# A change to a kernel

A Trainium2 kernel in raw Bass. Each change is traced through the code before it is run; then its result is given, and at the end why.

## The inputs

From the reference program:

~~~python
kernel_name = 'mk_sandwich_d1_jaxref_r4_b61a87'
_drawn_inputs = setup_inputs
def setup_inputs(seed: int=0):
    np.random.seed(seed)
    _w = jnp.asarray
    def _L0_attn_setup():
        import jax, jax.numpy as jnp
        import numpy as np
        N_IN = 256
        KSIZE = 31
        PAD_L = 30
        HEADS = 16
        key = jax.random.key(seed)
        k1, k2 = jax.random.split(key)
        B, T, C = (2, 512, N_IN)
        x = jax.random.normal(k1, (B, T, C), dtype=jnp.float32)
        w_lin = jax.random.normal(k2, (HEADS * KSIZE, C), dtype=jnp.float32) * (1.0 / np.sqrt(C))
        return {'x': x, 'w_lin': w_lin}
    _L0_attn_in = _L0_attn_setup()
    def _L0_ffn_setup():
        import jax, jax.numpy as jnp
        import numpy as np
        HIDDEN = 256
        MOE_FF = 128
        SHARED_FF = 704
        NUM_EXPERTS = 16
        TOP_K = 2
        NORM_TOPK = True
        key = jax.random.key(seed)
        ks = jax.random.split(key, 8)
        s = 0.02
        return {'layer_input': jax.random.normal(ks[0], (1, 512, HIDDEN), dtype=jnp.float32), 'gate_w': jax.random.normal(ks[1], (NUM_EXPERTS, HIDDEN), dtype=jnp.float32) * s, 'w_gate_up': jax.random.normal(ks[2], (NUM_EXPERTS, HIDDEN, 2 * MOE_FF), dtype=jnp.float32) * s, 'w_down': jax.random.normal(ks[3], (NUM_EXPERTS, MOE_FF, HIDDEN), dtype=jnp.float32) * s, 'shared_w_gate': jax.random.normal(ks[4], (SHARED_FF, HIDDEN), dtype=jnp.float32) * s, 'shared_w_up': jax.random.normal(ks[5], (SHARED_FF, HIDDEN), dtype=jnp.float32) * s, 'shared_w_down': jax.random.normal(ks[6], (HIDDEN, SHARED_FF), dtype=jnp.float32) * s, 'shared_gate_w': jax.random.normal(ks[7], (1, HIDDEN), dtype=jnp.float32) * s}
    _L0_ffn_in = _L0_ffn_setup()
    _d = {'L0_attn_x': _L0_attn_in['x'], 'L0_attn_w_lin': _L0_attn_in['w_lin'], 'L0_ffn_gate_w': _L0_ffn_in['gate_w'], 'L0_ffn_w_gate_up': _L0_ffn_in['w_gate_up'], 'L0_ffn_w_down': _L0_ffn_in['w_down'], 'L0_ffn_shared_w_gate': _L0_ffn_in['shared_w_gate'], 'L0_ffn_shared_w_up': _L0_ffn_in['shared_w_up'], 'L0_ffn_shared_w_down': _L0_ffn_in['shared_w_down'], 'L0_ffn_shared_gate_w': _L0_ffn_in['shared_gate_w']}
    _x0 = _d['L0_attn_x']
    _d['L0_attn_x'] = jax.random.normal(jax.random.fold_in(jax.random.key(seed), 1), (4, 2048, 256), dtype=_x0.dtype)
    del _x0
    return _d
def setup_inputs(seed=0):
    import zlib
    import numpy as np
    out = dict(_drawn_inputs(seed))
    spreads = {}
    factors = {}
    for name, (base, spread) in spreads.items():
        noise = np.random.default_rng([zlib.crc32(name.encode()), seed]).standard_normal(out[name].shape)
        drawn = base * np.exp(spread * noise) if base else spread * noise
        out[name] = jnp.asarray(drawn.astype(out[name].dtype))
    for name, factor in factors.items():
        out[name] = (out[name] * factor).astype(out[name].dtype)
    return out
~~~

## The kernel

This version passes the check below. Parts that the changes do not touch are left out, as marked.

~~~python
from contextlib import ExitStack
import concourse.bass as bass
from concourse import mybir
F32 = mybir.dt.float32
F32R = mybir.dt.float32r
U32 = mybir.dt.uint32
I32 = mybir.dt.int32
ALU = mybir.AluOpType
ACT = mybir.ActivationFunctionType
AX = mybir.AxisListType
P = 128
BATCH, SEQ, C = 4, 2048, 256
T = BATCH * SEQ
HEADS, KS, HC = 16, 31, 16
CC = C // P
J = 32
HALVES = 2
NB = T // J // HALVES
NBB = SEQ // J
HS, NG = 4, 4
SLOT_C = C // HS
MW = SLOT_C + HS
CB = 8
NCH = NB // CB
NT = T // P
FF, E, MF = 704, 16, 128
FT = 6
FL = FF - (FT - 1) * P
GW = 18
TOPK = 2
# ... lines 31 to 37 left out
def build_program(nc, x, xp, wd, gw, wsh, wdn, we, out):
# ... lines 39 to 46 left out
    with ExitStack() as ctx:
        def sb(name, shape, dt=F32):
            return ctx.enter_context(nc.sbuf_tensor(name, shape, dt))
# ... lines 50 to 53 left out
        logits = sb("logits", [P, NT, GW])
# ... lines 55 to 59 left out
        pb = [ctx.enter_context(nc.psum_tensor(f"bank{i}", [P, 512], F32)) for i in range(8)]
        top = TopTwo(nc, logits, sb, ctx.enter_context(nc.semaphore("top_step")))
        attention(nc, x, xp, wd, gw, xn_d, yn_d, ynt_d, x2_d, ident, ones, neg_half, eps, logits, top, pb)
# ... lines 63 to 67 left out
        routing(nc, logits, slots, share, shgate, block_expert, no_row, xg_d, cleared, sems, yt, ynt_d, ident, ones,
                wsh, wdn, split, top, pb)
        with ExitStack() as inner:
            eh = inner.enter_context(nc.sbuf_tensor("eh", [P, E, 3 * C], F32R))
            el = inner.enter_context(nc.sbuf_tensor("el", [P, E, 3 * C], F32R))
            shared_and_scatter(nc, sems, we, split, eh, el, yt, ynt_d, yn_d, xg_d, first_d, slots, shgate, sh_d, cleared, pb)
            experts(nc, sems, eh, el, yt, ynt_d, first_d, xg_d, yg_d, ident, ones, block_expert, pb)
        shared_and_combine(nc, sems, split, yt, first_d, ynt_d, x2_d, yg_d, sh_d, ones, neg_half, eps, slots, share, shgate, out, pb)
class TopTwo:
    EARLY = NT - 8
    def __init__(self, nc, logits, sb, s_step):
        self.nc, self.logits, self.s_step, self.steps = nc, logits, s_step, 0
# ... lines 80 to 83 left out
    def done(self, ve, ins):
        self.steps += 1
        ins.then_inc(self.s_step, 1)
# ... lines 87 to 89 left out
        return t[:, :, None].to_broadcast([P, n, E])
    def find(self, ve, lo, hi, pick, rest):
        v, n = self.nc.vector, hi - lo
        lg = self.logits[:, lo:hi, 0:E]
        rv = self.rev[:, None, :].to_broadcast([P, n, E])
        for k in range(TOPK):
            src = lg if k == 0 else rest[:]
            best, which = self.best[:, k, lo:hi], self.which[:, k, lo:hi]
            self.done(ve, v.tensor_reduce(best, src, AX.X, ALU.max))
            self.done(ve, v.tensor_tensor(pick[:], src, self.over_experts(best, n), ALU.is_equal))
            self.done(ve, v.tensor_tensor(pick[:], pick[:], rv, ALU.mult))
            self.done(ve, v.tensor_reduce(which, pick[:], AX.X, ALU.max))
            if k == 0:
                self.done(ve, v.tensor_tensor(pick[:], rv, self.over_experts(which, n), ALU.is_equal))
                self.done(ve, v.scalar_tensor_tensor(rest[:], pick[:], -3e38, lg, ALU.mult, ALU.add))
def skewed(eng, count, *work):
    lead, lag = max(0, *(o for o, _ in work)), max(0, *(-o for o, _ in work))
    def step(i, q):
        for offset, f in work:
            if not isinstance(i, int) or 0 <= i + offset < count:
                f(i + offset, (q + offset) % 2)
    U = 4 if count - lead - lag >= 8 else 2
    turns = (count - lead - lag) // U
    for i in range(-lead, lag):
        step(i, i % 2)
    with eng.Fori(0, turns) as k:
        for u in range(U):
            step(k * U + (lag + u), (lag + u) % 2)
    for i in range(lag + U * turns, count + lag):
        step(i, i % 2)
def attention(nc, x, xp, wd, gw, xn_d, yn_d, ynt_d, x2_d, ident, ones, neg_half, eps, logits, top, pb):
    x_blk = xp.rearrange("(h u) (b j) c -> h (u b) j c", h=HALVES, j=J)
    x_nat = x.rearrange("a (n p) c -> (a n) p c", p=P)
    NPR = J // 2
    with ExitStack() as ctx:
        def sb(name, shape, dt=F32):
            return ctx.enter_context(nc.sbuf_tensor(name, shape, dt))
        def sem(name):
            return ctx.enter_context(nc.semaphore(name))
        wraw = sb("wraw", [P, CC, 2 * J, HEADS])
        wh = sb("wh", [P, CC, 2 * J, HEADS], F32R)
        wl = sb("wl", [P, CC, 2 * J, HEADS], F32R)
        xt = sb("xt", [P, 2, 2, C])
        xn = sb("xn", [P, 2, 2, C])
        st = sb("st", [P, 2, 2, 6])
        mv = sb("mv", [P, 2, 2, 2])
        rstd = sb("rstd", [P, 2, 2])
        shift = sb("shift", [P, 2, 2])
        xth = sb("xth", [P, 2, 2, C], F32R)
        xtl = sb("xtl", [P, 2, 2, C], F32R)
        mx = sb("mx", [P, 2, 2, HEADS])
        ew = sb("ew", [P, 2, 2, NG, HS, J])
        probs = sb("probs", [P, NB, NG, J])
        xbd = sb("xbd", [P, 2, CB + 1, MW, NG])
        am = sb("am", [P, 2, NG, CB, 2, J])
        mask = sb("mask", [P, 2, J])
        xr = sb("xr", [P, 2, 2, C])
        rs = sb("rs", [P, 2, HEADS])
        av = sb("av", [P, 2, 2, C])
        st2 = sb("st2", [P, 2, 2, 6])
        mv2 = sb("mv2", [P, 2, 4, 2])
        rstd2 = sb("rstd2", [P, 2, 4])
        shift2 = sb("shift2", [P, 2, 4])
        x2 = sb("x2", [P, 2, 2, C])
        st3 = sb("st3", [P, 2, 2, 6])
        yn = sb("yn", [P, 2, 2, C])
        ynt = sb("ynt", [P, 2, 2, CC, P])
        gws = sb("gws", [P, CC, GW])
        pick = sb("a_pick", [P, top.EARLY, E])
        rest = sb("a_rest", [P, top.EARLY, E])
        zero = sb("zero", [P, C])
        names = """ve_passed sp_passed w_in0 w_in1 w_hi w_lo zeros consts ident_ok places_ok gw_in padded
            x_in0 x_in1 st_ok mv_ok var_ok dev_ok norm_ok xn_ok xn_out0 xn_out1
            psx_full xth_ok xtl_ok psl_full mx_ok sub_ok exp_ok pse_full probs_ok
            xs_in0 xs_in1 am_ok pso_full rs_ok av_ok st2_ok mv2_ok var2_ok dev2_ok norm2_ok
            z_ok xr_in0 xr_in1 x2_ok st3_ok mv3_ok yn_ok psy_full ynt_ok psg_full lg_ok
            x2_out0 x2_out1 yn_out0 yn_out1 ynt_out0 ynt_out1""".split()
        s = {n: sem(n) for n in names}
        block = ctx.enter_context(nc.Block())
        psx, psl, pse = (pb[0][:, 0:C], pb[0][:, C:2 * C]), (pb[2:4], pb[4:6]), (pb[1], pb[6])
# ... lines 170 to 175 stand in the diff
            for j in range(2):
                taps_step(0, NPR + j)
                product_step(0, j - 2)
            for i in range(NCH - 3):
                product_step(0, i)
            for i in range(NCH - 3, NCH + 7):
                product_step(0, i)
                taps_step(1, i - NCH - 1)
            for i in range(6, NPR):
                taps_step(1, i)
            for j in range(2):
                taps_step(1, NPR + j)
                product_step(1, j - 2)
            for i in range(NCH + 7):
                product_step(1, i)
        def at(h, i, f):
            if 0 <= i < 16:
                f(h * 16 + i)
        @block.sync
        def _(sp):
            def load_x(n):
                sp.wait_ge(s["xn_ok"], n * 2 + 2)
                sp.dma_start(xt[:, n % 2], x_blk[n // NPR, :, bass.ds(n % NPR * 2, 2), :]).then_inc(s[f"x_in{n % 2}"], 16)
            def store_xn(n):
                sp.wait_ge(s["xn_ok"], n * 2 + 6)
                for u in range(2):
                    sp.dma_start(xn_d[n // NPR * 2 + u, 1:, bass.ds(n % NPR * 2, 2), :],
                                 xn[64 * u:64 * u + 64, n % 2]).then_inc(s[f"xn_out{n % 2}"], 16)
            def load_xs(n):
                q = n % 2
                if n == 0:
                    wait_apart(sp, s["sp_passed"], s["padded"], 64)
                    wait_apart(sp, s["sp_passed"], s["places_ok"], PLACES)
                if n % NCH == 0:
                    for k in range(2):
                        wait_apart(sp, s["sp_passed"], s[f"xn_out{k}"], (n // NCH + 1) * (NPR * 16))
                sp.wait_ge(s["pso_full"], n + 1)
                start = n // NCH * (2 * (NBB + 1)) + n % NCH * CB + n % NCH // (NCH // 2)
                for k in range(HS):
                    sp.dma_start(xbd[32 * k:32 * k + 32, q, :, HC * k:HC * k + HC, :].rearrange("p b r g -> p b (r g)"),
                                 xn_rows[bass.ds(start, CB + 1), :, k * SLOT_C:(k + 1) * SLOT_C].rearrange("b j c -> j b c")
                                 ).then_inc(s[f"xs_in{q}"], 16)
            def load_xr(n):
                sp.wait_ge(s["x2_ok"], n * 2 + 2)
                sp.dma_start(xr[:, n % 2], x_nat[bass.ds(n * 2, 2)].rearrange("t p c -> p t c")).then_inc(s[f"xr_in{n % 2}"], 16)
            def store_x2(n):
                sp.wait_ge(s["x2_ok"], n * 2 + 6)
                sp.dma_start(x2_d[bass.ds(n * 2, 2)].rearrange("t p c -> p t c"), x2[:, n % 2]).then_inc(s[f"x2_out{n % 2}"], 16)
            def store_yn(n):
                sp.wait_ge(s["yn_ok"], n * 2 + 6)
                sp.dma_start(yn_d[bass.ds(n * 2, 2)].rearrange("t p c -> p t c"), yn[:, n % 2]).then_inc(s[f"yn_out{n % 2}"], 16)
            def store_ynt(n):
                sp.wait_ge(s["ynt_ok"], n * 2 + 2)
                sp.dma_start(ynt_d[bass.ds(n * 2, 2)].rearrange("n p c t -> p n c t"), ynt[:, n % 2]).then_inc(s[f"ynt_out{n % 2}"], 16)
            def taps_step(h, i):
                at(h, i + 4, load_x)
                at(h, i + 2, store_xn)
                if h == 0 and i == 0:
                    sp.dma_start(gws[:], gw).then_inc(s["gw_in"], 16)
                    sp.wait_ge(s["zeros"], 1)
                    for a in range(BATCH):
                        sp.dma_start(xn_d[a, 0], zero[0:J, 0:C]).then_inc(s["padded"], 16)
            def product_step(h, i):
                at(h, i + 2, load_xs)
                at(h, i, load_xr)
                at(h, i - 2, store_x2)
                at(h, i - 4, store_yn)
                at(h, i - 5, store_ynt)
            flow(taps_step, product_step)
            for q in range(2):
                for name in ("x2_out", "yn_out", "ynt_out"):
                    sp.wait_ge(s[f"{name}{q}"], HALVES * NCH * 8)
        @block.gpsimd
        def _(po):
            nc.gpsimd.memset(zero[:], 0.0).then_inc(s["zeros"], 1)
            nc.gpsimd.memset(neg_half[:], -0.5).then_inc(s["consts"], 1)
            nc.gpsimd.memset(eps[:], EPS).then_inc(s["consts"], 1)
            nc.gpsimd.memset(ident[:], 0.0).then_inc(s["consts"], 1)
            po.wait_ge(s["zeros"], 1)
            po.wait_ge(s["consts"], 3)
# ... lines 256 to 292 left out
            def scales23(h, i):
                if i < NCH:
                    po.wait_ge(s["mv2_ok"], (h * NCH + i) * 2 + 2)
                if i >= 2:
                    po.wait_ge(s["mv3_ok"], (h * NCH + i - 2) * 2 + 2)
                scales(h * (NCH + 2) + i, i % 2, mv2, rstd2, shift2, 2, 0 if i < NCH else 2, 4 if i >= 2 else 2)
# ... lines 299 to 307 left out
            def taps_step(h, i):
                at(h, i + 3, scales1)
                if h == 0:
                    places(i)
            def product_step(h, i):
                at(h, i - 2, residual)
                if 0 <= i - 1 < NCH + 2:
# ... lines 315 to 318 left out
        def _(ve):
            for name, credit in (("xtl_ok", 2), ("sub_ok", 4), ("av_ok", 4)):
                ve.sem_inc(s[name], credit)
            def spread(n):
# ... lines 323 to 328 left out
                for u in range(2):
# ... lines 330 to 332 left out
                    nc.vector.tensor_tensor(
                        ew[:, q, u].rearrange("p g k r -> p k g r"),
                        psl[q][u][:].rearrange("p (r k g) -> p k g r", k=HS, g=NG),
                        mx[:, q, u].rearrange("p (k g) -> p k g", k=HS)[:, :, :, None].to_broadcast([P, HS, NG, J]),
# ... lines 337 to 350 left out
            def masked(n):
                h, i, q = n // NCH, n % NCH, n % 2
# ... lines 353 to 357 left out
                for g in range(NG):
# ... lines 359 to 362 left out
            def divided(n):
                q = n % 2
                for t in range(2):
                    m = n * 2 + t
                    pv = pso[q][t][:, 0:NG * MW].rearrange("p (g w) -> p g w", g=NG)
                    ve.wait_ge(s["pso_full"], n + 3)
                    nc.vector.reciprocal(rs[:, t].rearrange("p (k g) -> p g k", g=NG),
                                         pv[:, :, SLOT_C:MW]).then_inc(s["rs_ok"], 1)
                    ve.wait_ge(s["rs_ok"], m + 1)
                    nc.vector.tensor_tensor(
                        av[:, q, t].rearrange("p (k g r) -> p g k r", k=HS, g=NG),
                        pv[:, :, 0:SLOT_C].rearrange("p g (k r) -> p g k r", k=HS),
                        rs[:, t].rearrange("p (k g) -> p g k", g=NG)[:, :, :, None].to_broadcast([P, NG, HS, HC]),
                        ALU.mult).then_inc(s["av_ok"], 1)
                for t in range(2):
                    m = n * 2 + t
                    ve.wait_ge(s["av_ok"], m + 5)
                    nc.vector.bn_stats(st2[:, q, t], av[:, q, t]).then_inc(s["st2_ok"], 1)
                for t in range(2):
                    m = n * 2 + t
                    wait_apart(ve, s["ve_passed"], s["st2_ok"], m + 1)
                    nc.vector.bn_aggr(mv2[:, q, t], st2[:, q, t]).then_inc(s["mv2_ok"], 1)
            def moments3(n):
                ve.wait_ge(s["norm2_ok"], n // NCH * (NCH + 2) + n % NCH + 1)
                for t in range(2):
                    ve.wait_ge(s["x2_ok"], n * 2 + t + 5)
                    nc.vector.bn_stats(st3[:, n % 2, t], x2[:, n % 2, t]).then_inc(s["st3_ok"], 1)
                for t in range(2):
                    wait_apart(ve, s["ve_passed"], s["st3_ok"], n * 2 + t + 1)
                    nc.vector.bn_aggr(mv2[:, n % 2, 2 + t], st3[:, n % 2, t]).then_inc(s["mv3_ok"], 1)
            def taps_step(h, i):
                at(h, i - 1, spread)
                at(h, i + 1, low)
                at(h, i + 3, moments)
                if h == 0 and i == -2:
                    for c in range(CC):
                        ve.wait_ge(s["w_hi"], c + 1)
                        nc.vector.tensor_tensor(wl[:, c], wraw[:, c], wh[:, c].bitcast(F32), ALU.subtract).then_inc(s["w_lo"], 1)
            def product_step(h, i):
                at(h, i + 1, masked)
                at(h, i - 1, divided)
                at(h, i - 2, moments3)
            flow(taps_step, product_step)
            top.done(ve, nc.vector.tensor_copy(top.rev[:], top.iota[:]))
            ve.wait_ge(s["lg_ok"], top.EARLY + 2)
            top.find(ve, 0, top.EARLY, pick, rest)
        @block.scalar
        def _(act):
            for c in range(CC):
                act.dma_start(wraw[:, c], wd[:, c]).then_inc(s[f"w_in{c}"], 16)
            act.preload_act_table(ACT.Exp)
            for name, credit in (("xn_ok", 4), ("yn_ok", 4), ("lg_ok", 2)):
                act.sem_inc(s[name], credit)
            def weights_high(c):
                act.wait_ge(s[f"w_in{c}"], 16)
                nc.scalar.activation(wh[:, c], wraw[:, c], ACT.Copy).then_inc(s["w_hi"], 1)
            def normal(n):
                q = n % 2
                act.wait_ge(s["norm_ok"], n + 1)
                if n > 1:
                    act.wait_ge(s[f"xn_out{q}"], n // 2 * 32)
                for u in range(2):
                    nc.scalar.activation(xn[:, q, u], xt[:, q, u], ACT.Identity,
                                         scale=rstd[:, q, u:u + 1], bias=shift[:, q, u:u + 1]).then_inc(s["xn_ok"], 1)
            def high(n):
                for u in range(2):
                    m = n * 2 + u
                    act.wait_ge(s["psx_full"], n * 2 + 2)
                    act.wait_ge(s["psl_full"], m + 1)
                    nc.scalar.activation(xth[:, n % 2, u], psx[u], ACT.Copy).then_inc(s["xth_ok"], 1)
            def exps(n):
                for u in range(2):
                    act.wait_ge(s["sub_ok"], n * 2 + u + 5)
                    nc.scalar.activation(ew[:, n % 2, u], ew[:, n % 2, u], ACT.Exp).then_inc(s["exp_ok"], 1)
            def keep(n):
                if n == NPR:
                    act.wait_ge(s["am_ok"], NCH * NG)
                for u in range(2):
                    act.wait_ge(s["pse_full"], n * 2 + u + 5)
                    nc.scalar.activation(probs[:, :, :, bass.ds(n % NPR * 2 + u, 1)].rearrange("p b g j -> p g b j"),
                                         pse[u][:].rearrange("p (g b j) -> p g b j", g=NG, j=1),
                                         ACT.Copy).then_inc(s["probs_ok"], 1)
            def put_logits(n):
# ... lines 446 to 452 stand in the diff
                for t in range(2):
                    nc.scalar.activation(av[:, q, t], av[:, q, t], ACT.Identity, scale=rstd2[:, q, t:t + 1],
                                         bias=shift2[:, q, t:t + 1]).then_inc(s["z_ok"], 1)
            def normal2(n):
                q = n % 2
                act.wait_ge(s["norm2_ok"], n // NCH * (NCH + 2) + n % NCH + 3)
                if n > 1:
                    act.wait_ge(s[f"yn_out{q}"], n // 2 * 16)
                for t in range(2):
                    nc.scalar.activation(yn[:, q, t], x2[:, q, t], ACT.Identity, scale=rstd2[:, q, 2 + t:3 + t],
                                         bias=shift2[:, q, 2 + t:3 + t]).then_inc(s["yn_ok"], 1)
            def turned(n):
                q = n % 2
                if n > 1:
                    act.wait_ge(s[f"ynt_out{q}"], n // 2 * 16)
                for t in range(2):
                    act.wait_ge(s["psy_full"], n * 2 + 2)
                    nc.scalar.activation(ynt[:, q, t], psy[t].rearrange("p (c t) -> p c t", c=CC), ACT.Copy
                                         ).then_inc(s["ynt_ok"], 1)
            def taps_step(h, i):
                at(h, i - 2, keep)
                at(h, i + 1, high)
                at(h, i - 1, exps)
                if h == 0 and i == -2:
                    weights_high(0)
                at(h, i + 2, normal)
# ... lines 479 to 487 stand in the diff
        def _(pe):
            for name, credit in (("psl_full", 4), ("pse_full", 4), ("pso_full", 2)):
                pe.sem_inc(s[name], credit)
            pe.wait_ge(s["ident_ok"], 1)
            def turn_x(n):
                if n == NPR:
                    pe.wait_ge(s["av_ok"], (NCH - 1) * 2 + 4)
                for u in range(2):
                    m = n * 2 + u
                    pe.wait_ge(s["xn_ok"], m + 5)
                    pe.wait_ge(s["xtl_ok"], n * 2 + 2)
                    for c in range(CC):
                        ins = nc.tensor.transpose(psx[u][:, c * P:(c + 1) * P], xn[:, n % 2, u, c * P:(c + 1) * P], ident[:])
                    ins.then_inc(s["psx_full"], 1)
            def taps(n):
                q = n % 2
                if n == NPR:
                    pe.wait_ge(s["av_ok"], NCH * 2 + 4)
                for u in range(2):
                    m = n * 2 + u
                    pe.wait_ge(s["xtl_ok"], m + 3)
                    pe.wait_ge(s["sub_ok"], m + 1)
                    k = 0
                    for c in range(CC):
                        if n == 0:
                            pe.wait_ge(s["w_lo"], c + 1)
                        for a, w in ((xth, wh), (xth, wl), (xtl, wh)):
                            ins = nc.tensor.matmul(psl[q][u][:], a[:, q, u, c * P:(c + 1) * P],
                                                   w[:, c, bass.ds(31 - (n % NPR * 2 + u), J), :],
                                                   start=(k == 0), stop=(k == 5))
                            k += 1
                    ins.then_inc(s["psl_full"], 1)
            def turn_e(n):
                for u in range(2):
                    pe.wait_ge(s["exp_ok"], n * 2 + u + 1)
                    for g in range(NG):
                        ins = nc.tensor.transpose(pse[u][:, g * P:(g + 1) * P],
                                                  ew[:, n % 2, u, g].rearrange("p k r -> p (k r)"), ident[:])
                    ins.then_inc(s["pse_full"], 1)
            def products(n, t):
                q = n % 2
                pe.wait_ge(s[f"xs_in{q}"], (n // 2 + 1) * 16 * HS)
                pe.wait_ge(s["av_ok"], n * 2 + t + 1)
                for g in range(NG):
                    pe.wait_ge(s["am_ok"], n * NG + g + 1)
                    for side in range(2):
                        for b in range(CB // 2):
                            e = t * (CB // 2) + b
                            ins = nc.tensor.matmul(pso[q][t][J * b:J * b + J, g * MW:(g + 1) * MW],
                                                   am[:, q, g, e, side], xbd[:, q, e + side, :, g],
                                                   start=(g == 0 and side == 0), stop=(g == NG - 1 and side == 1),
                                                   skip_group_check=True)
                if t == 1:
                    ins.then_inc(s["pso_full"], 1)
            def turn_yn(n):
# ... lines 543 to 549 stand in the diff
            def router(n):
# ... lines 551 to 559 stand in the diff
                at(h, i - 2, turn_e)
# ... lines 561 to 570 stand in the diff
        def sb(name, shape, dt=F32):
            return ctx.enter_context(nc.sbuf_tensor(name, shape, dt))
        def sem(name):
            return ctx.enter_context(nc.semaphore(name))
        NBK = NBLK + 1
        rev, best = top.rev, top.best
        pick = sb("pick", [P, NT - top.EARLY, E])
        rest = sb("rest", [P, NT - top.EARLY, E])
        hot = sb("hot", [P, TOPK, NT, E])
        below = sb("below", [P, P])
        below_r = sb("below_r", [P, P], F32R)
        ones_r = sb("ones_r", [P, P], F32R)
        NBT = -(-NBK // P)
        blk_i = sb("blk_i", [P, NBT], I32)
        blk = sb("blk", [P, NBT])
        both = sb("both", [P, NT, E], F32R)
        gap = sb("gap", [P, NT])
        den = sb("den", [P, NT])
        zs = sb("zs", [P, NT])
        cs = sb("cs", [P, E, NT])
        ones_l = sb("ones_l", [P, E, NT])
        upto = sb("upto", [P, E, NT])
        edge = sb("edge", [P, E + 1])
        cnt = sb("cnt", [P, E])
        nblk = sb("nblk", [P, E])
        cblk = sb("cblk", [P, E])
        base = sb("base", [P, E])
        pos = sb("pos", [P, NT, E])
        at = sb("at", [P, TOPK, NT, E])
        slot_f = sb("slot_f", [P, TOPK, NT])
        passed = sb("passed_b", [P, NBT, E])
        bcol = sb("bcol", [P, NBT])
        clear_f = sb("clear_f", [1, E + 1])
        clear_i = sb("clear_i", [1, E + 1], I32)
        has = sb("has", [1, E])
        last = sb("last", [1, E])
        s_clear = sem("r_clear")
        gh, gl, dh, dl = split
        graw = sb("graw", [P, CC, 2 * FF])
        draw = sb("draw", [P, FT, C])
        s_w_in, s_split = sem("r_w_in"), sem("r_split")
        s_turn = sem("r_turn")
        s_iota, s_below, s_gap, s_exp, s_hot, s_sums = (
            sem(n) for n in "r_iota r_below r_gap r_exp r_hot r_sums".split())
        block = ctx.enter_context(nc.Block())
        def clear(eng, which):
            eng.wait_ge(s_clear, 2)
            rows = xg_d.rearrange("(b p) c -> b p c", p=P)
            for e in which:
                b = eng.value_load(clear_i[0:1, e:e + 1], min_val=0, max_val=SPARE + E - 1 if e < E else SPARE - E)
                n = 1 if e < E else E
                eng.dma_start(rows[bass.ds(b, n)].rearrange("b p c -> p b c"), no_row[:, None, :].to_broadcast([P, n, C])
                              ).then_inc(cleared, 16)
        @block.sync
        def _(sp):
            sp.dma_start(graw[:], wsh).then_inc(s_w_in, 16)
            sp.dma_start(draw[:], wdn).then_inc(s_w_in, 16)
            for n in range(2):
                load_turned(sp, sems, yt, ynt_d, n, n)
            clear(sp, range(E // 2))
        @block.gpsimd
        def _(po):
            nc.gpsimd.memset(no_row[:], 0.0).then_inc(s_clear, 1)
            nc.gpsimd.iota(blk_i[:], pattern=[[P, NBT]], base=0, channel_multiplier=1).then_inc(s_iota, 1)
            nc.gpsimd.memset(below[:], 1.0).then_inc(s_below, 1)
            nc.gpsimd.memset(ones_l[:], 1.0).then_inc(s_iota, 1)
            po.wait_ge(s_below, 1)
            nc.gpsimd.affine_select(out=below[:], in_=below[:], compare_op=ALU.is_gt, fill=0.0, base=0,
                                    pattern=[[1, P]], channel_multiplier=-1).then_inc(s_below, 1)
            po.wait_ge(s_split, 2)
            nc.gpsimd.tensor_tensor(gl[:], graw[:], gh[:].bitcast(F32), ALU.subtract)
            nc.gpsimd.tensor_tensor(dl[:], draw[:], dh[:].bitcast(F32), ALU.subtract)
        @block.scalar
        def _(act):
            act.preload_act_table(ACT.Exp)
            nc.scalar.activation(ones_r[:], ones[:], ACT.Copy)
            act.wait_ge(s_below, 2)
            nc.scalar.activation(below_r[:], below[:], ACT.Copy).then_inc(s_below, 1)
            act.wait_ge(s_gap, 1)
            nc.scalar.activation(gap[:], gap[:], ACT.Exp).then_inc(s_exp, 1)
            nc.scalar.activation(zs[:], logits[:, :, E], ACT.Exp, scale=-1.0).then_inc(s_exp, 1)
            act.wait_ge(s_w_in, 32)
            nc.scalar.activation(gh[:], graw[:], ACT.Copy).then_inc(s_split, 1)
            nc.scalar.activation(dh[:], draw[:], ACT.Copy).then_inc(s_split, 1)
            clear(act, range(E // 2, E + 1))
        @block.tensor
        def _(pe):
# ... lines 658 to 660 left out
            for k in range(2):
                nc.tensor.matmul(pb[k][:], below_r[:], hb[:, 512 * k:512 * k + 512], start=True, stop=True).then_inc(s_sums, 1)
            for k in range(2):
                nc.tensor.matmul(pb[2 + k][:], ones_r[:], hb[:, 512 * k:512 * k + 512], start=True, stop=True).then_inc(s_sums, 1)
            pe.wait_ge(s_turn, 1)
            for k in range(NBT):
                ins = nc.tensor.matmul(pb[4][0:1, k * P:(k + 1) * P], bcol[:, k:k + 1], ident[:], start=True, stop=True)
            ins.then_inc(s_turn, 1)
        @block.vector
        def _(ve):
            def done(ins):
                top.done(ve, ins)
# ... lines 673 to 691 left out
            for k in range(2):
                done(v.tensor_copy(cs[:, :, half * k:half * k + half],
                                   pb[2 + k][:].rearrange("p (t e) -> p e t", e=E)))
# ... lines 695 to 713 left out
            for k in range(2):
                done(v.tensor_tensor(pos[:, half * k:half * k + half], pb[k][:].rearrange("p (t e) -> p t e", e=E),
                                     upto[:, :, half * k:half * k + half].rearrange("p e t -> p t e"), ALU.add))
            for k in range(TOPK):
                done(v.tensor_tensor(at[:, k], hot[:, k], pos[:], ALU.mult))
                done(v.tensor_reduce(slot_f[:, k], at[:, k], AX.X, ALU.add))
# ... lines 720 to 725 left out
            done(v.tensor_copy(block_expert[:, 0:NBK], pb[4][0:1, 0:NBK]))
# ... lines 727 to 731 left out
class Shared:
    SEMS = "yt_in0 yt_in1 yh_ok yl_ok gu_full sg_ok hf_ok hh_ok hl_ok dn_full so_ok".split()
    def __init__(self, ctx, nc, name, sems, base, split, yt, ynt_d, shgate, so, pb):
        def sb(n, shape, dt=F32):
            return ctx.enter_context(nc.sbuf_tensor(name + n, shape, dt))
        self.nc, self.base, self.ynt_d, self.shgate, self.so, self.pb = nc, base, ynt_d, shgate, so, pb
# ... lines 738 to 759 left out
    def split_high(self, act, i, q):
        act.wait_ge(self.s[f"yt_in{q}"], (self.base + i - q) * 8 + 16)
        self.nc.scalar.activation(self.yh[:, q].rearrange("p c (t n) -> p t c n", t=4), self.yt[:, q], ACT.Copy
                                  ).then_inc(self.s["yh_ok"], 1)
    def silu(self, act, i, q, m):
        f, k, g = self.size(m), m % 2, (m + FT * q) % 4
        act.wait_ge(self.s["gu_full"], (self.base + i) * FT + m + 1)
        self.nc.scalar.activation(self.sg[0:f, k], self.pb[2 * k][0:f, :], ACT.Silu).then_inc(self.s["sg_ok"], 1)
        act.wait_ge(self.s["hf_ok"], (self.base + i) * FT + m + 3)
        self.nc.scalar.activation(self.hh[0:f, g], self.hf[0:f, k], ACT.Copy).then_inc(self.s["hh_ok"], 1)
    def leave(self, act, i, q):
        n = self.base + i
        act.wait_ge(self.s["dn_full"], n + 1)
        for t in range(4):
            self.nc.scalar.activation(self.so[:, t:t + 1], self.pb[4 + 2 * q + t // 2][:, None, (t % 2) * C:(t % 2 + 1) * C], ACT.Copy,
# ... lines 775 to 783 left out
    def gated(self, ve, i, q, m):
        f, k = self.size(m), m % 2
        ve.wait_ge(self.s["sg_ok"], (self.base + i) * FT + m + 1)
        up = self.pb[2 * k + 1][:] if m < FT - 1 else self.pb[2 * k][FL:2 * FL, :]
# ... lines 788 to 793 left out
    def gate_up(self, pe, i, q, m):
# ... lines 795 to 798 left out
        for half in range(2 if m < FT - 1 else 1):
            col = (2 * m + half) * P
            j = 0
            for c in range(CC):
                for w, y in ((self.gh, self.yh), (self.gh, self.yl), (self.gl, self.yh)):
                    ins = self.nc.tensor.matmul(self.pb[2 * k + half][:], w[:, c, col:col + P], y[:, q, c, :],
                                                start=(j == 0), stop=(j == 5))
                    j += 1
        ins.then_inc(self.s["gu_full"], 1)
    def down(self, pe, i, q, m):
        g, f = (m + FT * q) % 4, self.size(m)
        pe.wait_ge(self.s["hl_ok"], (self.base + i) * FT + m + 1)
        for t in range(4):
            o = self.pb[4 + 2 * q + t // 2][:, (t % 2) * C:(t % 2 + 1) * C]
            for j, (a, w) in enumerate(((self.hh, self.dh), (self.hh, self.dl), (self.hl, self.dh))):
                ins = self.nc.tensor.matmul(o, a[0:f, g, t * P:(t + 1) * P], w[0:f, m, :],
                                            start=(m == 0 and t % 2 == 0 and j == 0), stop=(m == FT - 1 and j == 2),
                                            skip_group_check=True)
        if m == FT - 1:
            ins.then_inc(self.s["dn_full"], 1)
    def products(self, pe):
        def chunk(i, q, first=False, last=False):
            if first:
                self.gate_up(pe, i, q, 0)
                self.gate_up(pe, i, q, 1)
            for m in range(FT):
                if m + 2 < FT:
                    self.gate_up(pe, i, q, m + 2)
                elif not last:
                    self.gate_up(pe, i + 1, 1 - q, m + 2 - FT)
                self.down(pe, i, q, m)
        self.chunks(pe, chunk)
def shared_and_scatter(nc, sems, we, split, eh, el, yt, ynt_d, yn_d, xg_d, first_d, slots, shgate, sh_d, cleared, pb):
    with ExitStack() as ctx:
# ... lines 833 to 840 left out
        sh = Shared(ctx, nc, "s_", sems, 0, split, yt, ynt_d, shgate, so, pb)
# ... lines 842 to 880 left out
        def _(act):
            act.preload_act_table(ACT.Silu)
            def chunk(i, q, first=False, last=False):
                if first:
                    sh.split_high(act, i, q)
                for m in range(FT):
# ... lines 887 to 892 left out
                    if m in (3, 4):
                        act.wait_ge(s[f"e_in{m - 3}"], i * 16 + 16)
                        nc.scalar.activation(eh[:, bass.ds(i * EPC + m - 3, 1)], eraw[:, m - 3:m - 2], ACT.Copy).then_inc(s["e_hi"], 1)
# ... lines 896 to 928 left out
        def _(pe):
            sh.products(pe)
def experts(nc, sems, eh, el, yt, ynt_d, first_d, xg_d, yg_d, ident, ones, block_expert, pb):
    NBK = NBLK + 1
    with ExitStack() as ctx:
        def sb(name, shape, dt=F32):
            return ctx.enter_context(nc.sbuf_tensor(name, shape, dt))
        def sem(name):
            return ctx.enter_context(nc.semaphore(name))
# ... lines 938 to 951 left out
        px, pg, ph, py = pb[0:2], pb[2:4], pb[4:6], pb[6:8]
# ... lines 953 to 991 left out
        def _(pe):
            pe.sem_inc(s["x_full"], R)
            def turn_x(b, r):
                pe.wait_ge(xg_in[r], (b - r) * (16 // R) + 16)
                for c in range(CC):
                    ins = nc.tensor.transpose(px[r % 2][:, c * P:(c + 1) * P], xg[:, r, c * P:(c + 1) * P], ident[:])
                ins.then_inc(s["x_full"], 1)
# ... lines 999 to 1010 left out
            def gate_up(b, r):
# ... lines 1012 to 1014 left out
                for c in range(CC):
                    for a, w in ((xh, eh), (xh, el), (xl, eh)):
                        ins = nc.tensor.matmul(pg[r % 2][:, 0:2 * MF], a[:, r % 2, c * P:(c + 1) * P],
                                               w[:, bass.ds(e, 1), c * C:(c + 1) * C], start=(j == 0), stop=(j == 5))
                        j += 1
                ins.then_inc(s["gu_full"], 1)
# ... lines 1021 to 1023 left out
            def down(b, r):
# ... lines 1025 to 1027 left out
                for j, (a, w) in enumerate(((hh, eh), (hh, el), (hl, eh))):
                    ins = nc.tensor.matmul(py[r % 2][:, 0:C], a[:, r % 2], w[:, bass.ds(e, 1), 2 * C:3 * C],
                                           start=(j == 0), stop=(j == 2))
                ins.then_inc(s["y_full"], 1)
# ... lines 1032 to 1034 left out
        def _(act):
            act.preload_act_table(ACT.Silu)
            def x_high(b, r):
                act.wait_ge(s["x_full"], b + 1 + R)
                nc.scalar.activation(xh[:, r % 2], px[r % 2][:, 0:C], ACT.Copy).then_inc(s["xh_ok"], 1)
# ... lines 1040 to 1042 left out
            def h_high(b, r):
                act.wait_ge(s["ht_full"], b + 1)
                nc.scalar.activation(hh[:, r % 2], ph[r % 2][:, 0:P], ACT.Copy).then_inc(s["hh_ok"], 1)
# ... lines 1046 to 1064 left out
def shared_and_combine(nc, sems, split, yt, first_d, ynt_d, x2_d, yg_d, sh_d, ones, neg_half, eps, slots, share, shgate, out, pb):
    out_t = out.rearrange("a (n p) c -> (a n) p c", p=P)
    G = 4
    with ExitStack() as ctx:
        def sb(name, shape, dt=F32):
            return ctx.enter_context(nc.sbuf_tensor(name, shape, dt))
# ... lines 1071 to 1085 left out
        sh = Shared(ctx, nc, "c_", sems, SHARED_CHUNKS, split, yt, ynt_d, shgate, so, pb)
# ... lines 1087 to 1243 left out
        def _(pe):
            sh.products(pe)
def _layouts(i):
# ... lines 1247 to 1249 left out
    ring = ring.reshape(HEADS, 2 * J, HS, NG, HC).swapaxes(3, 4).reshape(HEADS, 2 * J, C)
    wd = ring.transpose(2, 1, 0).reshape(CC, P, 2 * J, HEADS).transpose(1, 0, 2, 3)
    g = np.concatenate([i["L0_ffn_gate_w"], i["L0_ffn_shared_gate_w"], np.zeros((GW - E - 1, C), "f")], 0)
    gw = g.T.reshape(CC, P, GW).transpose(1, 0, 2)
# ... lines 1254 to 1260 left out
    xp = i["L0_attn_x"].reshape(BATCH, SEQ, HS, NG, HC).swapaxes(3, 4).reshape(BATCH, SEQ, C)
# ... lines 1262 to 1274 left out
~~~

## The check

Each version is built for the chip and then run in the instruction-level simulator with its race detector on. The run must end, and the outputs must be finite and agree with the reference within bounds. A version can fail by a data race, a semaphore race, a deadlock, NaN or inf, wrong values, a read of memory that it has not written, or a refusal by the build. The simulator fills memory that was never written with NaN and refuses most reads of bytes that still belong to an earlier tile.

## Change 1, to the kernel above

~~~diff
--- before.py
+++ after.py
@@ -170,6 +170,13 @@
         pso, psy = (pb[0:2], pb[2:4]), (pb[7][:, 0:C], pb[7][:, C:2 * C])
         xn_rows = xn_d.rearrange("a b j c -> (a b) j c")
         PLACES = 2 + 4 * HS
+        ROUTED = 6
+        def apart(n):
+            return n >= NCH or n + ROUTED < NCH
+        def logits_place(n, t):
+            if apart(n):
+                return pb[4 + n % 2][:, t * C:t * C + GW]
+            return psy[t][:, 0:GW]
         def flow(taps_step, product_step):
             for i in range(-4, NPR):
                 taps_step(0, i)
@@ -446,7 +453,7 @@
                 for t in range(2):
                     m = n * 2 + t
                     act.wait_ge(s["psg_full"], n * 2 + 2)
-                    nc.scalar.activation(logits[:, m:m + 1, :], psy[t][:, None, 0:GW], ACT.Copy).then_inc(s["lg_ok"], 1)
+                    nc.scalar.activation(logits[:, m:m + 1, :], logits_place(n, t)[:, None, :], ACT.Copy).then_inc(s["lg_ok"], 1)
             def centred(n):
                 q = n % 2
                 act.wait_ge(s["norm2_ok"], n // NCH * (NCH + 2) + n % NCH + 1)
@@ -479,9 +486,9 @@
                 if h == 0 and i == -2:
                     weights_high(1)
             def product_step(h, i):
-                at(h, i - 6, put_logits)
                 at(h, i - 2, centred)
                 at(h, i - 4, normal2)
+                at(h, i - ROUTED, put_logits)
                 at(h, i - 5, turned)
             flow(taps_step, product_step)
         @block.tensor
@@ -543,7 +550,10 @@
                 for t in range(2):
                     m = n * 2 + t
                     pe.wait_ge(s["yn_ok"], m + 5)
-                    pe.wait_ge(s["lg_ok"], n * 2 + 2)
+                    if n > 0:
+                        pe.wait_ge(s["ynt_ok"], n * 2)
+                    if n == 0 or not apart(n - 1):
+                        pe.wait_ge(s["lg_ok"], n * 2 + 2)
                     for c in range(CC):
                         ins = nc.tensor.transpose(psy[t][:, c * P:(c + 1) * P], yn[:, n % 2, t, c * P:(c + 1) * P], ident[:])
                     ins.then_inc(s["psy_full"], 1)
@@ -551,9 +561,11 @@
                 if n == 0:
                     pe.wait_ge(s["gw_in"], 16)
                 pe.wait_ge(s["ynt_ok"], n * 2 + 2)
+                if n > 1:
+                    pe.wait_ge(s["lg_ok"], n * 2)
                 for t in range(2):
                     for c in range(CC):
-                        ins = nc.tensor.matmul(psy[t][:, 0:GW], ynt[:, n % 2, t, c], gws[:, c, :],
+                        ins = nc.tensor.matmul(logits_place(n, t), ynt[:, n % 2, t, c], gws[:, c, :],
                                                start=(c == 0), stop=(c == CC - 1))
                     ins.then_inc(s["psg_full"], 1)
             def taps_step(h, i):
@@ -561,10 +573,10 @@
                 at(h, i + 1, turn_x)
                 at(h, i, taps)
             def product_step(h, i):
-                at(h, i - 6, router)
                 at(h, i, lambda n: products(n, 0))
+                at(h, i, lambda n: products(n, 1))
+                at(h, i - ROUTED, router)
                 at(h, i - 5, turn_yn)
-                at(h, i, lambda n: products(n, 1))
             flow(taps_step, product_step)
 def routing(nc, logits, slots, share, shgate, block_expert, no_row, xg_d, cleared, sems, yt, ynt_d, ident, ones, wsh, wdn, split, top, pb):
     with ExitStack() as ctx:
~~~

### Trace

1. The hunks, in the diff's order.
 - Names: `ROUTED = 6`, `apart(n)`, and `logits_place(n, t)`, which gives `pb[4 + n % 2]` columns 0:18 or 256:274, or else `psy[t][:, 0:GW]` in bank 7.
 - `put_logits`: the ACT source becomes `logits_place(n, t)[:, None, :]`.
 - ACT `product_step`: `put_logits` moves behind `centred` and `normal2`, still ahead of `turned`.
 - `turn_yn`: adds a wait `ynt_ok >= 2n` for n > 0; `lg_ok >= 2n+2` stays only for n == 0 or when n-1 is not apart.
 - `router`: adds `lg_ok >= 2n` for n > 1; the matmul target is `logits_place(n, t)`.
 - PE `product_step`: order becomes products 0, products 1, router, turn_yn.

2. Constants. T = 8192, NB = 8192/32/2 = 128, NCH = 16, NPR = 16. `at` runs f only for 0 <= i < 16, with n = 16h + i. `flow` consists of Python loops over plain ints, so `apart` is decided at build time. It is true for n = 0..9 and 16..31, and false for 10..15.

3. Are the new operands legal? `logits_place` returns a [128, 18] fp32 PSUM view inside one bank. The offset for t = 1 is 256, so columns 256..273 lie below 512. PE writes PSUM and ACT reads it. `[:, None, :]` makes [128, 1, 18], matching `logits[:, m:m + 1, :]`. The names are defined in `attention` before any engine body. Nothing is refused here.

4. Can the t = 1 matmul damage t = 0 in the same bank? `start=(c == 0)` for t = 1 clears the bank's written-bits after t = 0 has finished both its matmuls. The Trainium skill's PSUM page says such a start clears bits, not data, and t = 0 receives no more accumulation. ACT reads only after `psg_full >= n * 2 + 2`, so after both tiles; PE is then not writing that bank for this n. This closes.

5. Who else uses banks 4 and 5 in `attention`? `psl` is `(pb[2:4], pb[4:6])`, so odd pairs of `taps` use them. `pso` is banks 0..3, `pse` is 1 and 6, `psx` is 0, `psy` is 7. The only sharer is `taps` with q = 1, read by DVE in `spread`.

6. First trip: does `router(0)`, at product_step(0, 6), overwrite bank 4 before `spread(15)` has read it? `taps(15)` runs at taps_step(0, 15), `spread(15)` at taps_step(0, 16). PE `turn_e(15)`, at taps_step(0, 17), waits `exp_ok >= 31` and then 32. ACT `exps(15)` waits `sub_ok >= n*2+u+5`, that is 35 and 36, where the credit is 4, so all 32 subtractions from `psl` have completed. The subtraction takes `mx`, the row maximum of the same scores; the lines that form it are left out, but `spread` forms it on DVE ahead of the subtraction, whose later `sub_ok` increment covers that read too. PE holds that chain before `router(0)`. For `router(16)`, at product_step(1, 6), the same chain goes through `turn_e(31)` at taps_step(1, 17). This closes.

7. The other direction: `taps(17)` writes banks 4 and 5 while half 0 is still routing. It runs at taps_step(1, 1), paired with product_step(0, 18). Routers 0..9 run at steps 6..15; 10..15 at steps 16..21, all in `psy`. Have `put_logits(8)` (bank 4) and `put_logits(9)` (bank 5) finished? `lg_ok` starts at credit 2 and stands at 2k+4 after `put_logits(k)`. `router(10)` waits 20, which is k = 8. `turn_yn(11)`, at step 16, has n-1 = 10 not apart and waits 24, which is k = 10. Both stand on PE ahead of step 18. The last bank-5 read is ordered by that `lg_ok >= 24`.

8. Reuse of banks 4 and 5 between routers. `router(n)` waits `lg_ok >= 2n`, which is k = n-2, the previous owner of that bank. n = 2 waits 4 (`put_logits(0)`); n = 9 waits 18 (k = 7); n = 31 waits 62 (k = 29). n = 0 and 1 have no earlier logits there; n = 1 uses bank 5, covered by step 6.

9. Bank 7 now: is the removed `lg_ok` wait missed? `turn_yn(n)` must follow `turned(n-1)`, and `put_logits(n-1)` when that read bank 7.
 - n = 5: `ynt_ok >= 10`, two increments for each of `turned(0..4)`. The printed ACT credits name only `xn_ok`, `yn_ok`, `lg_ok`, and `router` uses the same scale with 2n+2.
 - n = 10: n-1 = 9 is apart, so only `ynt_ok >= 20` is needed.
 - n = 11..16: `lg_ok` 24..34; 34 is exactly `put_logits(15)`.
 - n = 17: the last logits in bank 7 were released at n = 16.
 `router(10)` writes bank 7 after `ynt_ok >= 22`, so after both reads of `turned(10)`. `router(11)` follows `turn_yn(11)` and its wait on `put_logits(10)`. No unordered pair is found.

10. SBUF side of the reordering. `turned(n)` rewrites `ynt[:, n % 2]`, which `router(n-2)` read: `turned(n)` at step n+5 comes after `put_logits(n-1)` on ACT, which waits on `psg_full` of `router(n-1)`; PE matmuls complete in order. `normal2(n)`, now ahead of `put_logits`, rewrites `yn[:, n % 2]` read by `turn_yn(n-2)`: `turned(n-2)`, at ACT step n+3, waited `psy_full` of that transpose. `normal2(n)` runs at step n+4. Both hold.

11. Does PE moving `products(n, 1)` up expose its operands? It waits `xs_in`, `av_ok >= 2n+2` and `am_ok`. With credit 4, `divided(n-2)` brings `av_ok` to 2n+2, so `pso[q]` has been read. `pso_full` is still raised after t = 1. Nothing depended on `turn_yn` standing between.

12. Can a cycle form? At PE step i, `turn_yn(i-5)` (in the shared-bank case) waits on `put_logits(i-6)`, at ACT step i behind `centred(i-2)` and `normal2(i-4)`.
 - Those two wait `norm2_ok` up to scales index i-2, at Pool step i-1.
 - That needs `mv2` of `divided(i-2)` (DVE step i-1, after products of PE step i-2) and `mv3` of `moments3(i-4)` (DVE step i-2, from Pool `residual(i-4)`).
 - `put_logits(i-6)` needs `router(i-6)`, ahead of `turn_yn(i-5)` on PE and itself waiting on `turned(i-6)` and `put_logits(i-8)` of earlier ACT steps.
 - `turned(i-5)` follows `put_logits(i-6)` and needs `turn_yn(i-5)`, which needs only what precedes it.
 - `store_yn` and `store_ynt` waits reach back two pairs.
 Every arrow leads to an earlier place; the parts of `masked`, `scales` and `residual` left out are not touched.

13. Semaphores: `lg_ok` and `ynt_ok` are raised by ACT alone in the printed lines, in queue order, so each new threshold names one increment. The tail is complete: `router(31)` and `put_logits(31)` fall at product_step(1, 21), inside range(23), and `top.find` still waits 58 on the same count. Values are unchanged: same operands, same accumulation order, another bank.

14. Weighing. No fault was met. The riskiest new access is `taps(17)` writing banks 4 and 5 after the logits of pairs 8 and 9; `router(10)` and `turn_yn(11)` on `lg_ok` close it, with `turn_e`'s `exp_ok` wait closing the reverse case. The version is expected to pass, with the left-out lines as the remaining doubt.

Verdict before the run: it passes the check (chance of passing: 90 in 100).

### Result

The version passed the check.

## Why change 1 passed

A near version failed with a data race:

~~~text
PsumBankConflict: PSUM bank conflict (core 0): DVE READ(bank0) and the earlier PE WRITE(bank0) both use PSUM bank 0, partitions 0-31, and nothing orders them: the earlier instruction is PE instruction #838 and engine DVE is only synchronized with PE instructions through #836.
Prior Instruction I-5443 :  PE Matmult out=[dt.float32@bank0_set+272:[[512, 128], [1, 18]]] in=[dt.float32@gws_set+18:[[36, 128], [1, 18]], dt.float32@ynt_set+128:[[1024, 128], [1, 128]]] start_tensor_calc=False stop_tensor_calc=True tile_size=(128, 128) tile_position=(0, 0)  update:S[psg_full]++1
[cut]
~~~

From that version to this one:

~~~diff
--- before.py
+++ after.py
@@ -172,7 +172,9 @@
         PLACES = 2 + 4 * HS
         ROUTED = 6
+        def apart(n):
+            return n >= NCH or n + ROUTED < NCH
         def logits_place(n, t):
-            if n % NCH + ROUTED < NCH:
-                return pso[n % 2][t][:, NG * MW:NG * MW + GW]
+            if apart(n):
+                return pb[4 + n % 2][:, t * C:t * C + GW]
             return psy[t][:, 0:GW]
         def flow(taps_step, product_step):
@@ -551,5 +553,5 @@
                     if n > 0:
                         pe.wait_ge(s["ynt_ok"], n * 2)
-                    if n % NCH == 0 or n % NCH - 1 + ROUTED >= NCH:
+                    if n == 0 or not apart(n - 1):
                         pe.wait_ge(s["lg_ok"], n * 2 + 2)
                     for c in range(CC):
~~~

The easiest place to break was the bank that takes the logits while attention is still running. `router(n-6)` now stands on PE directly behind `products(n, 1)`, and the `pso_full` that releases `divided(n)` comes from `products(n, 1)`. DVE may therefore read `pso[n % 2]` while the router writes.

The near version put the logits at `pso[n % 2][t][:, NG * MW:NG * MW + GW]`, column 4 × 68 = 272 of the bank that `divided(n)` reads, since n and n-6 have one parity. Its message shows that matmul: `bank0_set+272`, `gws_set+18` (c = 1), `ynt_set+128` (slot 0, t = 0). DVE was synchronized through #836, likely the last product, and the write is #838, likely the second matmul of `router(0)` against `divided(6)`; the printed part of the message gives the reader only as DVE. Different columns do not help: by the message and the Trainium skill's PSUM page, two engines may not meet unordered in one bank and quadrant.

`return pb[4 + n % 2][:, t * C:t * C + GW]` moves the logits to banks that only the odd `taps` and `spread` use. `apart` sends pairs 10 to 15 to `psy`, and `lg_ok` orders pairs 8 and 9 before `taps(17)`; `turn_e`'s `exp_ok` wait orders `spread(15)` before `router(0)`.

On a chip. No chip run of this version is shown, and a pass in the simulator leaves that open.

The trace in hindsight. The forecast was right. Steps 5 to 7 decide it: the sharer of banks 4 and 5 is named, and both directions are ordered. Step 5 lists `pso` in banks 0 to 3, but the trace never says that the new router order would collide with `divided` there, which is the danger the near run shows.

Step 8 is false in "which is k = n-2, the previous owner of that bank". That holds for n = 2..9 and 18..31. For n = 16 and 17 the waits 32 and 34 name pairs 14 and 15, whose logits lay in bank 7; the previous users of banks 4 and 5 were odd `taps`, which step 6 orders.

The pass settles for the checker the doubt over left-out parts of `spread`, `masked`, `scales` and `residual` in steps 6 and 12.

To carry over. When a matmul output moves to another PSUM bank and its issue order changes, list every engine that touches that bank in any column, and find the wait that orders each against the new write in both directions, including where the next half's work begins.
